# A change to a kernel

A Trainium2 kernel in Tile. Each change is traced through the code before it is run; then its result is given, and at the end why.

## The inputs

From the reference program:

~~~python
kernel_name = 'mk_adj_preln_d2_adj_64_8a1050'
~~~

The reference program's inputs, by name, type and shape:

~~~text
x: float32 [4096, 64]
adj: float32 [4096, 4096]
L0_gnn_weight: float32 [64, 64]
L0_gnn_bias: float32 [64]
L1_gnn_weight: float32 [64, 64]
L1_gnn_bias: float32 [64]
~~~

## The kernel

This version passes the check below. Parts that the changes do not touch are left out, as marked.

~~~python
import math
from contextlib import ExitStack
import numpy as np
import concourse.bass as bass
import concourse.tile as tile
from concourse import mybir
from concourse.masks import make_identity, make_lower_triangular
from concourse._compat import with_exitstack
F32 = mybir.dt.float32
BF16 = mybir.dt.bfloat16
F8 = mybir.dt.float8e4
AF = mybir.ActivationFunctionType
ALU = mybir.AluOpType
AX = mybir.AxisListType
PSUM = bass.MemoryType.PSUM
P = 128
LN_EPS = 1e-5
MIN_NORM = 1e-15
DEG_MIN = 1e-8
MAX_NEIGH = 100.0
CLIP2 = 2.0 * math.atanh(float(np.float32(1.0 - 1e-5)))
HALF_CLIP2 = float(np.float32(CLIP2 / 2.0))
CLIP2 = 2.0 * HALF_CLIP2
U_MIN = 2e-4
U_SLOPE = 2.0 * (2.0 / 3.0 - 8.0 / 15.0 * U_MIN)
Y_MIN = 2.0 ** -24
B_MIN = 1e-7
LN_SHIFT = 34
# ... lines 29 to 36 stand in the diff
    adj: bass.AP,
    w0: bass.AP,
    b0: bass.AP,
    w1: bass.AP,
    b1: bass.AP,
    out: bass.AP,
):
    nc = tc.nc
    N, D = x.shape
    NB = N // P
    SB = 4
    SW = SB * P
    NS = NB // SB
    DA = D + 2
    x_v = x.rearrange("(b p) c -> p b c", p=P)
    out_v = out.rearrange("(b p) c -> p b c", p=P)
    const = ctx.enter_context(tc.tile_pool(name="const", bufs=1))
    maskp = ctx.enter_context(tc.tile_pool(name="mask", bufs=1))
    vp = ctx.enter_context(tc.tile_pool(name="vp", bufs=1, space=bass.MemoryType.DRAM))
    nc.scalar.preload_act_table_set("natural_log_exp_and_others")
    ident = const.tile([P, P], F32, name="ident")
    make_identity(nc, ident)
    ones = const.tile([P, P], F32, name="ones")
    nc.vector.memset(ones, 1.0)
    shp_c = const.tile([P, 1], F32, name="shp_c")
    nc.vector.memset(shp_c, 0.5 * LN_SHIFT * LN2)
    shm_c = const.tile([P, 1], F32, name="shm_c")
    nc.vector.memset(shm_c, -0.5 * LN_SHIFT * LN2)
    low_c = const.tile([P, 1], F32, name="low_c")
    nc.vector.memset(low_c, U_SLOPE * U_MIN)
    one_deg = const.tile([P, D + 3], BF16, name="one_deg")
    nc.vector.memset(one_deg, 0.0)
    nc.vector.memset(one_deg[:, D + 2 : D + 3], 1.0)
    ident_b = const.tile([P, P], BF16, name="ident_b")
    nc.vector.tensor_copy(ident_b, ident)
    w0_sb = const.tile([D, D], F32, name="w0_sb")
    nc.scalar.dma_start(out=w0_sb, in_=w0)
    w1_sb = const.tile([D, D], F32, name="w1_sb")
    nc.scalar.dma_start(out=w1_sb, in_=w1)
    b0_sb = const.tile([P, D], F32, name="b0_sb")
    nc.scalar.dma_start(out=b0_sb, in_=b0.partition_broadcast(P))
    b1_sb = const.tile([P, D], F32, name="b1_sb")
    nc.scalar.dma_start(out=b1_sb, in_=b1.partition_broadcast(P))
    def cols(t, n=D):
        return t.unsqueeze(2).to_broadcast([t.shape[0], t.shape[1], n])
    def layernorm_relu(pool, xin, h, sq):
        mean = pool.tile([P, NB], F32, name="ln_mean")
        ve = pool.tile([P, NB], F32, name="ln_ve")
        r = pool.tile([P, NB], F32, name="ln_r")
        t = pool.tile([P, NB], F32, name="ln_t")
        nc.vector.tensor_reduce(mean, xin, AX.X, ALU.add)
        nc.vector.tensor_scalar(mean, mean, 1.0 / D, None, ALU.mult)
        nc.vector.tensor_tensor(h, xin, cols(mean), ALU.subtract)
        nc.scalar.activation(sq, h, AF.Square)
        nc.vector.tensor_reduce(ve, sq, AX.X, ALU.add)
        nc.vector.tensor_scalar(ve, ve, 1.0 / D, LN_EPS, ALU.mult, ALU.add)
        nc.scalar.activation(r, ve, AF.Ln)
        nc.scalar.activation(r, r, AF.Exp, scale=-0.5)
        nc.vector.tensor_tensor(t, r, r, ALU.mult)
        nc.vector.tensor_tensor(t, t, ve, ALU.mult)
        nc.vector.tensor_scalar(t, t, -0.5, 1.5, ALU.mult, ALU.add)
        nc.vector.tensor_tensor(r, r, t, ALU.mult)
        nc.vector.scalar_tensor_tensor(h, h, 0.0, cols(r), ALU.max, ALU.mult)
    masks = [maskp.tile([P, NB, SW], F8, name=f"mask{s}") for s in range(NS)]
    v_dram = vp.tile([N, D], F32, name="v_dram")
    with ExitStack() as l0:
        keep = l0.enter_context(tc.tile_pool(name="keep", bufs=1))
        hb = keep.tile([P, NB, DA + 1], F32, name="hb")
        lhs = keep.tile([DA, N], F32, name="lhs")
        bv = keep.tile([P, NB], F32, name="bv")
        ab = keep.tile([P, NB], F32, name="ab")
        rb = keep.tile([P, NB], F32, name="rb")
        sg = keep.tile([P, NB], F32, name="sg")
        nsg = keep.tile([P, NB], F32, name="nsg")
        kap = keep.tile([P, NB], F32, name="kap")
        with tc.tile_pool(name="prep", bufs=1) as prep, tc.tile_pool(
            name="prep_ps", bufs=2, space=PSUM
        ) as pps:
            xin = prep.tile([P, NB, D], F32, name="xin")
            nc.sync.dma_start(out=xin, in_=x_v)
            h = prep.tile([P, NB, D], F32, name="h")
            sq = prep.tile([P, NB, D], F32, name="sq")
            x2 = prep.tile([P, NB], F32, name="x2")
# ... lines 120 to 136 left out
                tp = pps.tile([P, SW], F32, name="tp")
# ... lines 138 to 140 left out
        adjp = l0.enter_context(tc.tile_pool(name="adjp", bufs=4))
# ... lines 142 to 145 left out
        fin = l0.enter_context(tc.tile_pool(name="fin", bufs=1))
        ps_u = l0.enter_context(tc.tile_pool(name="ps_u", bufs=2, space=PSUM))
        ps_a = l0.enter_context(tc.tile_pool(name="ps_a", bufs=2, space=PSUM))
        ps_g = l0.enter_context(tc.tile_pool(name="ps_g", bufs=2, space=PSUM))
        ps_m = l0.enter_context(tc.tile_pool(name="ps_m", bufs=2, space=PSUM))
# ... lines 151 to 156 left out
            tp = ps_m.tile([P, SW], F32, name="mi")
# ... lines 158 to 161 left out
            sp = ps_m.tile([P, SW], F32, name="mi")
# ... lines 163 to 174 left out
        def load(s, j):
            a_sb = adjp.tile([P, SB, P], F32, name="a_sb")
            nc.sync.dma_start(
                out=a_sb,
                in_=adj[bass.ts(s, SW), bass.ts(j, P)].rearrange("(b p) f -> p b f", p=P),
            )
            return a_sb
# ... lines 182 to 211 left out
        def transpose(t):
            a_ps = ps_a.tile([P, SW], BF16, name="a_ps")
            upper = t["a"].bitcast(BF16)
            for k in range(SB):
                nc.tensor.transpose(a_ps[:, bass.ts(k, P)], upper[:, k, 1 : 2 * P : 2], ident_b)
            nc.scalar.activation(masks[t["s"]][:, t["j"], :], a_ps, AF.Copy, saturate=False)
        def aggregate(t):
            s, j, r = t["s"], t["j"], t["r"]
            at = masks[s][:, j, :]
            g = t["gr"]["g"][0 : DA + 1, :]
            nc.tensor.matmul(g, lhsT=one_deg, rhs=at, start=(j == 0), stop=False)
            nc.vector.tensor_tensor(r, at, r, ALU.mult)
            nc.tensor.matmul(g, lhsT=hb[:, j, :], rhs=r, start=False, stop=(j == NB - 1))
        def finish(s, gr):
            bs = bass.ts(s, SB)
            gs = fin.tile([DA + 1, SW], F32, name="gs")
            nc.scalar.copy(gs, gr["g"][0 : DA + 1, :])
            gp = ps_m.tile([P, SW], F32, name="mi")
# ... lines 230 to 234 left out
            kd = fin.tile([P, SB], F32, name="kd")
# ... lines 236 to 256 left out
            tp = ps_m.tile([P, SW], F32, name="mi")
            for k in range(SB):
                nc.tensor.transpose(tp[0:D, bass.ts(k, P)], tmp[:, k, :], ident)
            at = fin.tile([DA + 1, SW], F32, name="gs")
            nc.scalar.copy(at[0:D, :], tp[0:D, :])
            tr = ps_m.tile([P, SW], F32, name="mi")
# ... lines 263 to 277 left out
        tiles = [(s, j) for s in range(NS) for j in range(NB)]
        live = {}
# ... lines 280 to 302 left out
    l1 = ctx.enter_context(tc.tile_pool(name="l1", bufs=1))
    x1 = l1.tile([P, NB, D], F32, name="x1")
    sup = l1.tile([P, NB, 2 * D], BF16, name="sup")
    sup3 = l1.tile([P, NB, D], BF16, name="sup3")
    tri_f = l1.tile([P, P], F32, name="tri_f")
    make_lower_triangular(nc, tri_f, val=1.0, diag=False)
    nc.vector.scalar_tensor_tensor(tri_f, ident, -BIG, tri_f, ALU.mult, ALU.add)
    before = l1.tile([P, P], BF16, name="before")
    nc.vector.tensor_copy(before, tri_f)
    rest = l1.tile([P, P], BF16, name="rest")
    nc.vector.tensor_scalar(rest, tri_f, -1.0, 1.0, ALU.mult, ALU.add)
    w_c = l1.tile([P, 1], F32, name="w_c")
    nc.vector.memset(w_c, -(BIG + W_SHIFT) * LN2)
    pair = l1.tile([P, D], F32, name="pair")
    nc.vector.tensor_tensor(pair, ident[:, 0:D], ident[:, D : 2 * D], ALU.add)
    rows = l1.tile([P, NB], mybir.dt.int32, name="rows")
    nc.gpsimd.iota(rows, pattern=[[P, NB]], base=0, channel_multiplier=1)
    with tc.tile_pool(name="mid", bufs=1) as mid, tc.tile_pool(name="mid2", bufs=2) as mid2, tc.tile_pool(
        name="mid_ps", bufs=2, space=PSUM
    ) as mps:
        nc.sync.dma_start(out=x1, in_=x_v)
        h = mid.tile([P, NB, D], F32, name="h1")
        sq = mid.tile([P, NB, D], F32, name="sq1")
        vn = mid.tile([P, NB], F32, name="vn")
        th = mid.tile([P, NB], F32, name="th")
# ... lines 328 to 345 left out
        for g in range(NS):
# ... lines 347 to 350 left out
            ht = mid2.tile([D, SW], F32, name="ht")
# ... lines 352 to 357 left out
            res = mid2.tile([P, SB, D], F32, name="res")
            nc.vector.tensor_copy(res, sp)
            parts = [sup[:, bs, 0:D], sup[:, bs, D : 2 * D], sup3[:, bs, :]]
            for n, part in enumerate(parts):
                nc.vector.tensor_copy(part, res)
                if n < 2:
                    nc.vector.tensor_tensor(res, res, part, ALU.subtract)
        nc.vector.tensor_tensor(x1, x1, b1_sb.unsqueeze(1).to_broadcast([P, NB, D]), ALU.add)
    wk = ctx.enter_context(tc.tile_pool(name="wk", bufs=8))
    fk = ctx.enter_context(tc.tile_pool(name="fk", bufs=2))
    def write(s, o_ps, pool):
        bs = bass.ts(s, SB)
        ot = fk.tile([P, SW], F32, name="ot")
        nc.scalar.mul(ot, o_ps, 2.0**W_SHIFT)
        rp = pool.tile([P, SW], F32, name=f"t{s % 4}")
        rpv = rp[:, 0 : SB * D].rearrange("p (k c) -> p k c", k=SB)
        for k in range(SB):
            nc.tensor.matmul(
                rpv[:, k, :], lhsT=ot[:, bass.ts(k, P)], rhs=pair, start=True, stop=True
            )
        o_sb = fk.tile([P, SB, D], F32, name="o_sb")
        nc.vector.tensor_tensor(o_sb, rpv, x1[:, bs, :], ALU.add)
        nc.sync.dma_start(out=out_v[:, bs, :], in_=o_sb)
    for half in range(2):
        with tc.tile_pool(name=f"ps_t{half}", bufs=1, space=PSUM) as ps_t, tc.tile_pool(
            name=f"ps_o{half}", bufs=1, space=PSUM
        ) as ps_o:
            groups = range(half * 4, half * 4 + 4)
            t_ps = {s: ps_t.tile([P, SW], F32, name=f"t{s % 4}") for s in groups}
            o_ps = {s: ps_o.tile([P, SW], F32, name=f"o{s % 4}") for s in groups}
            def gather(j, ws):
                for s, w in ws.items():
                    nc.tensor.matmul(
                        o_ps[s], lhsT=sup[:, j, :], rhs=w, start=(j == NB - 1), stop=(j == 0)
                    )
                for s, w in ws.items():
                    nc.tensor.matmul(
                        o_ps[s][0:D, :],
                        lhsT=sup3[:, j, :],
                        rhs=w,
                        start=False,
                        stop=(j == 0),
                        skip_group_check=True,
                    )
            with tc.manual_schedule():
                prev = None
                for j in reversed(range(NB)):
                    for s in groups:
                        nc.tensor.matmul(
                            t_ps[s],
                            lhsT=before,
                            rhs=masks[s][:, j, :],
                            start=(j == NB - 1),
                            stop=True,
                            skip_group_check=True,
                        )
                    if prev is not None:
                        gather(*prev)
                    ws = {}
                    for s in groups:
                        ws[s] = wk.tile([P, SW], BF16, name="w")
                        nc.scalar.activation(ws[s], t_ps[s], AF.Exp, bias=w_c, scale=-LN2)
                    if j:
                        for s in groups:
                            nc.tensor.matmul(
                                t_ps[s],
                                lhsT=rest,
                                rhs=masks[s][:, j, :],
                                start=False,
                                stop=False,
                                skip_group_check=True,
                            )
                    prev = (j, ws)
# ... lines 431 to 436 stand in the diff
    from concourse.bass_utils import run_bass_kernel_spmd as _run
    nc = _bacc.Bacc("TRN2", target_bir_lowering=False, num_devices=1)
    arrays, args = {}, []
    for name in _INS:
        a = np.ascontiguousarray(inputs[name])
        arrays[f"in_{name}"] = a
        args.append(
            nc.dram_tensor(f"in_{name}", a.shape, mybir.dt.from_np(a.dtype), kind="ExternalInput").ap()
        )
    args.append(nc.dram_tensor("out_0", (4096, 64), F32, kind="ExternalOutput").ap())
    with tile.TileContext(nc) as tc:
        kernel_body(tc, *args)
    r = _run(nc, [arrays], core_ids=[0])
    return r.results[0]["out_0"]
~~~

## The check

Each version is built for the chip and then run in the instruction-level simulator with its race detector on. The run must end, and the outputs must be finite and agree with the reference within bounds. A version can fail by a data race, a semaphore race, a deadlock, NaN or inf, wrong values, a read of memory that it has not written, or a refusal by the build. The simulator fills memory that was never written with NaN and refuses most reads of bytes that still belong to an earlier tile. Tile gives a tile its slot at its first write; tiles of one tag take their slots in the order in which the code first writes them, while other ready work may be reordered; a deadlock over slots is found when the kernel is built.

## Change 1, to the kernel above

~~~diff
--- before.py
+++ after.py
@@ -29,8 +29,17 @@
 LN2 = math.log(2.0)
 BIG = 128.0
 W_SHIFT = 26
+I32 = mybir.dt.int32
+QR = 1024
+CHUNK = 256
+CAND = 24
+MORE = 8
+MAIN = 64
+LIST = 104
+TAIL = LIST - MAIN
+REST = 64
 @with_exitstack
-def kernel_body(
+def dense_path(
     ctx: ExitStack,
     tc: tile.TileContext,
     x: bass.AP,
@@ -431,6 +440,680 @@
                 gather(*prev)
             for s in groups:
                 write(s, o_ps[s], ps_t)
+@with_exitstack
+def kernel_body(
+    ctx: ExitStack,
+    tc: tile.TileContext,
+    x: bass.AP,
+    adj: bass.AP,
+    w0: bass.AP,
+    b0: bass.AP,
+    w1: bass.AP,
+    b1: bass.AP,
+    out: bass.AP,
+):
+    nc = tc.nc
+    N, D = x.shape
+    NB = N // P
+    SB = 4
+    SW = SB * P
+    NS = NB // SB
+    NQ = N // QR
+    QB = QR // P
+    NG = P // 16
+    BL = NG + 1
+    DT = D + 1
+    HALF = N // 2
+    UC = 512
+    UT = HALF // UC
+    x_v = x.rearrange("(b p) c -> p b c", p=P)
+    out_v = out.rearrange("(b p) c -> p b c", p=P)
+    dram = ctx.enter_context(tc.tile_pool(name="dram", bufs=1, space=bass.MemoryType.DRAM))
+    tab_d = dram.tile([N, DT], F32, name="tab_d")
+    z_d = dram.tile([N, D], F32, name="z_d")
+    x1_d = dram.tile([N, D], F32, name="x1_d")
+    sup_d = dram.tile([N, 3 * D], BF16, name="sup_d")
+    tail_d = [dram.tile([P, TAIL], F32, name=f"tail_d{q}") for q in range(NQ)]
+    flag_d = dram.tile([1, 1], I32, name="flag_d")
+    def by_rows(t):
+        return t.rearrange("(b p) c -> p b c", p=P)
+    with ExitStack() as fast:
+        const = fast.enter_context(tc.tile_pool(name="const", bufs=1))
+        maskp = fast.enter_context(tc.tile_pool(name="mask", bufs=1))
+        nc.scalar.preload_act_table_set("natural_log_exp_and_others")
+        ident = const.tile([P, P], F32, name="ident")
+        make_identity(nc, ident)
+        ident_b = const.tile([P, P], BF16, name="ident_b")
+        nc.vector.tensor_copy(ident_b, ident)
+        shp_c = const.tile([P, 1], F32, name="shp_c")
+        nc.vector.memset(shp_c, 0.5 * LN_SHIFT * LN2)
+        shm_c = const.tile([P, 1], F32, name="shm_c")
+        nc.vector.memset(shm_c, -0.5 * LN_SHIFT * LN2)
+        b0_sb = const.tile([P, D], F32, name="b0_sb")
+        nc.scalar.dma_start(out=b0_sb, in_=b0.partition_broadcast(P))
+        b1_sb = const.tile([P, D], F32, name="b1_sb")
+        nc.scalar.dma_start(out=b1_sb, in_=b1.partition_broadcast(P))
+        w1_sb = const.tile([D, D], F32, name="w1_sb")
+        nc.scalar.dma_start(out=w1_sb, in_=w1)
+        w0_sb = const.tile([D + 2, DT], F32, name="w0_sb")
+        nc.vector.memset(w0_sb, 0.0)
+        nc.scalar.dma_start(out=w0_sb[0:D, 0:D], in_=w0)
+        nc.vector.tensor_copy(w0_sb[D : D + 2, D : D + 1], ident[D : D + 2, D : D + 1])
+        e_deg = ident[0 : D + 2, D + 1 : D + 2]
+        part_i = const.tile([P, 1], I32, name="part_i")
+        nc.gpsimd.iota(part_i, pattern=[[0, 1]], base=0, channel_multiplier=1)
+        grp_i = const.tile([P, 1], I32, name="grp_i")
+        nc.vector.tensor_scalar(grp_i, part_i, 4, None, ALU.logical_shift_right)
+        grp = const.tile([P, 1], F32, name="grp")
+        nc.vector.tensor_copy(grp, grp_i)
+        col8_i = const.tile([P, NG], I32, name="col8_i")
+        nc.gpsimd.iota(col8_i, pattern=[[1, NG]], base=0, channel_multiplier=0)
+        gm = const.tile([P, NG], F32, name="gm")
+        nc.vector.tensor_scalar(gm, col8_i, grp, None, ALU.is_equal)
+        pw_i = const.tile([P, 1], I32, name="pw_i")
+        nc.vector.tensor_scalar(pw_i, part_i, 15, None, ALU.bitwise_and)
+        nc.vector.tensor_scalar(pw_i, pw_i, 135, None, ALU.add)
+        nc.vector.tensor_scalar(pw_i, pw_i, 23, None, ALU.logical_shift_left)
+        OFF = P - NG
+        pk = const.tile([P, 2 * OFF + NG], BF16, name="pk")
+        nc.vector.memset(pk, 0.0)
+        nc.vector.tensor_scalar(pk[:, OFF : OFF + NG], gm, pw_i.bitcast(F32), None, ALU.mult)
+        gmb = const.tile([P, NG], BF16, name="gmb")
+        nc.vector.tensor_copy(gmb, gm)
+        jl_i = const.tile([1, UC], I32, name="jl_i")
+        nc.gpsimd.iota(jl_i, pattern=[[0, UC // CHUNK], [1, CHUNK]], base=0, channel_multiplier=0)
+        jl = const.tile([1, UC], BF16, name="jl")
+        nc.vector.tensor_copy(jl, jl_i)
+        ones_r = const.tile([1, P], BF16, name="ones_r")
+        nc.vector.memset(ones_r, 1.0)
+        ones_c = const.tile([P, 1], F32, name="ones_c")
+        nc.vector.memset(ones_c, 1.0)
+        NCH = HALF // CHUNK
+        choff_i = const.tile([P, NCH], I32, name="choff_i")
+        nc.gpsimd.iota(choff_i, pattern=[[CHUNK, NCH]], base=0, channel_multiplier=0)
+        choff = const.tile([P, NCH], F32, name="choff")
+        nc.vector.tensor_copy(choff, choff_i)
+        cg_i = const.tile([P, 1], I32, name="cg_i")
+        nc.vector.tensor_scalar(
+            cg_i, part_i, NG - 1, 16, ALU.bitwise_and, ALU.logical_shift_left
+        )
+        cg = const.tile([P, 1], F32, name="cg")
+        nc.vector.tensor_copy(cg, cg_i)
+        half_i = const.tile([P, 1], I32, name="half_i")
+        nc.vector.tensor_scalar(
+            half_i, part_i, 6, 11, ALU.logical_shift_right, ALU.logical_shift_left
+        )
+        half = const.tile([P, 1], F32, name="half")
+        nc.vector.tensor_copy(half, half_i)
+        row16_i = const.tile([P, 16], I32, name="row16_i")
+        nc.gpsimd.iota(row16_i, pattern=[[1, 16]], base=1, channel_multiplier=0)
+        row16 = const.tile([P, 16], F32, name="row16")
+        nc.vector.tensor_copy(row16, row16_i)
+        row128_i = const.tile([P, P], I32, name="row128_i")
+        nc.gpsimd.iota(row128_i, pattern=[[32, NG], [1, 16]], base=1, channel_multiplier=0)
+        row128 = const.tile([P, P], F32, name="row128")
+        nc.vector.tensor_copy(row128, row128_i)
+        full = const.tile([P, NQ, 6], F32, name="full")
+        nc.vector.memset(full, 0.0)
+        def cols(t, n=D):
+            return t.unsqueeze(2).to_broadcast([t.shape[0], t.shape[1], n])
+        def layernorm_relu(pool, xin, h, sq):
+            nb = xin.shape[1]
+            mean = pool.tile([P, nb], F32, name="ln_mean")
+            ve = pool.tile([P, nb], F32, name="ln_ve")
+            r = pool.tile([P, nb], F32, name="ln_r")
+            t = pool.tile([P, nb], F32, name="ln_t")
+            nc.vector.tensor_reduce(mean, xin, AX.X, ALU.add)
+            nc.vector.tensor_scalar(mean, mean, 1.0 / D, None, ALU.mult)
+            nc.vector.tensor_tensor(h, xin, cols(mean), ALU.subtract)
+            nc.scalar.activation(sq, h, AF.Square)
+            nc.vector.tensor_reduce(ve, sq, AX.X, ALU.add)
+            nc.vector.tensor_scalar(ve, ve, 1.0 / D, LN_EPS, ALU.mult, ALU.add)
+            nc.scalar.activation(r, ve, AF.Ln)
+            nc.scalar.activation(r, r, AF.Exp, scale=-0.5)
+            nc.vector.tensor_tensor(t, r, r, ALU.mult)
+            nc.vector.tensor_tensor(t, t, ve, ALU.mult)
+            nc.vector.tensor_scalar(t, t, -0.5, 1.5, ALU.mult, ALU.add)
+            nc.vector.tensor_tensor(r, r, t, ALU.mult)
+            nc.vector.scalar_tensor_tensor(h, h, 0.0, cols(r), ALU.max, ALU.mult)
+        masks = [maskp.tile([P, NB, SW], F8, name=f"mask{s}") for s in range(NS)]
+        with ExitStack() as l0:
+            keep = l0.enter_context(tc.tile_pool(name="keep", bufs=1))
+            hp = keep.tile([P, NB, 3, DT], BF16, name="hp")
+            bv = keep.tile([P, NB], F32, name="bv")
+            kap = keep.tile([P, NB], F32, name="kap")
+            adjp = l0.enter_context(tc.tile_pool(name="adjp", bufs=6))
+            ps_k = l0.enter_context(tc.tile_pool(name="ps_k", bufs=2, space=PSUM))
+            ps_a = l0.enter_context(tc.tile_pool(name="ps_a", bufs=2, space=PSUM))
+            ps_s = l0.enter_context(tc.tile_pool(name="ps_s", bufs=1, space=PSUM))
+            ps_m = l0.enter_context(tc.tile_pool(name="ps_m", bufs=2, space=PSUM))
+            lst = l0.enter_context(tc.tile_pool(name="lst", bufs=1))
+            with tc.tile_pool(name="prep", bufs=1) as prep, tc.tile_pool(name="prep2", bufs=1) as prep2:
+                xin = prep.tile([P, NB, D], F32, name="xin")
+                nc.sync.dma_start(out=xin, in_=x_v)
+                tab = prep.tile([P, NB, DT], F32, name="tab")
+                sq = prep.tile([P, NB, D], F32, name="sq")
+                x2 = prep.tile([P, NB], F32, name="x2")
+                ab = prep.tile([P, NB], F32, name="ab")
+                sg = prep.tile([P, NB], F32, name="sg")
+                h = tab[:, :, 1:DT]
+                layernorm_relu(prep, xin, h, sq)
+                nc.scalar.activation(sq, h, AF.Square)
+                nc.vector.tensor_reduce(x2, sq, AX.X, ALU.add)
+                nc.vector.tensor_scalar(bv, x2, -1.0, 1.0, ALU.mult, ALU.add)
+                nc.vector.tensor_scalar(ab, bv, -1.0, None, ALU.mult)
+                nc.vector.scalar_tensor_tensor(ab, bv, B_MIN, ab, ALU.max, ALU.max)
+                nc.vector.reciprocal(ab, ab)
+                nc.vector.tensor_scalar(kap, bv, MIN_NORM, 0.5, ALU.max, ALU.mult)
+                nc.vector.tensor_tensor(kap, kap, ab, ALU.mult)
+                nc.vector.tensor_scalar(sg, bv, 0.0, 2.0, ALU.is_ge, ALU.mult)
+                nc.vector.scalar_tensor_tensor(
+                    tab[:, :, 0:1], sg.unsqueeze(2), -1.0, ab.unsqueeze(2), ALU.add, ALU.mult
+                )
+                nc.sync.dma_start(out=by_rows(tab_d), in_=tab)
+                for g in range(NS):
+                    tp = ps_m.tile([P, SW], F32, name="mi")
+                    for k in range(SB):
+                        nc.tensor.transpose(tp[0:D, bass.ts(k, P)], h[:, g * SB + k, :], ident)
+                    ht = prep2.tile([D, SW], F32, name="ht")
+                    nc.scalar.copy(ht, tp[0:D, :])
+                    zp = ps_m.tile([P, SB, D], F32, name="mi")
+                    for k in range(SB):
+                        nc.tensor.matmul(
+                            zp[:, k, :], lhsT=ht[:, bass.ts(k, P)], rhs=w0_sb[0:D, 0:D],
+                            start=True, stop=True,
+                        )
+                    nc.scalar.copy(sq[:, bass.ts(g, SB), :], zp)
+                nc.sync.dma_start(out=by_rows(z_d), in_=sq)
+                for n in range(3):
+                    nc.vector.tensor_copy(hp[:, :, n, :], tab)
+                    if n < 2:
+                        nc.vector.tensor_tensor(tab, tab, hp[:, :, n, :], ALU.subtract)
+            gp = l0.enter_context(tc.tile_pool(name="gp", bufs=3))
+            blk = l0.enter_context(tc.tile_pool(name="blk", bufs=1))
+            blk2 = l0.enter_context(tc.tile_pool(name="blk2", bufs=2))
+            mid = l0.enter_context(tc.tile_pool(name="mid", bufs=1))
+            dts = []
+            for n in range(2):
+                t = blk.tile([P, BL, D + 2], F32, name=f"dt{n}")
+                nc.vector.memset(t[:, :, D + 1 : D + 2], 1.0)
+                dts.append(t)
+            quarters = {}
+            def load(q, n):
+                ct, part = divmod(n, 2)
+                if part == 0:
+                    key = ps_k.tile([P, UC], F32, name="key")
+                    nc.tensor.matmul(key, lhsT=ones_r, rhs=jl, start=True, stop=False)
+                    quarters[q]["key"] = key
+                key = quarters[q]["key"]
+                for c in range(2):
+                    for pair in range(2):
+                        a_ps = ps_a.tile([P, SB, 2, P], BF16, name="a_ps")
+                        for k2 in range(2):
+                            rb = part * 4 + pair * 2 + k2
+                            a_sb = adjp.tile([P, UC], F32, name="a_sb")
+                            lo = c * HALF + ct * UC
+                            nc.sync.dma_start(
+                                out=a_sb, in_=adj[bass.ts(q * QB + rb, P), lo : lo + UC]
+                            )
+                            upper = a_sb.bitcast(BF16)[:, 1 : 2 * UC : 2]
+                            at = OFF - c * 64 - rb * NG
+                            nc.tensor.matmul(
+                                key, lhsT=pk[:, at : at + P], rhs=upper, start=False,
+                                stop=(part == 1 and c == 1 and pair == 1 and k2 == 1),
+                            )
+                            for k in range(SB):
+                                nc.tensor.transpose(
+                                    a_ps[:, k, k2, :], upper[:, bass.ts(k, P)], ident_b
+                                )
+                        rb = q * QB + part * 4 + pair * 2
+                        jb = c * NB // 2 + ct * SB
+                        s, o = divmod(rb, SB)
+                        nc.scalar.activation(
+                            masks[s][:, jb : jb + SB, o * P : (o + 2) * P],
+                            a_ps.rearrange("p k b f -> p k (b f)"),
+                            AF.Copy,
+                            saturate=False,
+                        )
+            def search(q, n):
+                ct, part = divmod(n, 2)
+                if part == 0:
+                    return
+                key = quarters[q].pop("key")
+                cand = quarters[q]["cand"]
+                for k in range(UC // CHUNK):
+                    ch = ct * (UC // CHUNK) + k
+                    src = key[:, bass.ts(k, CHUNK)]
+                    for r in range(CAND // 8):
+                        top = cand[:, ch, r * 8 : r * 8 + 8]
+                        nc.vector.max(out=top, in_=src)
+                        if r < CAND // 8 - 1:
+                            nxt = lst.tile([P, CHUNK], F32, name="rest")
+                            nc.vector.match_replace(
+                                out=nxt, in_to_replace=top, in_values=src, imm_value=0.0
+                            )
+                            src = nxt
+            NCAND = NCH * CAND
+            def lists(q):
+                cand = quarters[q]["cand"]
+                fl = full[:, q, :]
+                nc.vector.tensor_reduce(fl[:, 0:1], cand[:, :, CAND - 1], AX.X, ALU.max)
+                nc.vector.tensor_scalar(fl[:, 0:1], fl[:, 0:1], 1.0 / CHUNK, None, ALU.mult)
+                k2 = lst.tile([P, NCAND + 3 * MORE], F32, name="k2")
+                joff = lst.tile([P, NCH, CAND], F32, name="joff")
+                ci = lst.tile([P, NCAND], I32, name="ci")
+                e = lst.tile([P, NCAND], I32, name="e")
+                p = lst.tile([P, NCAND], I32, name="p")
+                kk = lst.tile([P, NCAND], F32, name="kk")
+                w = cand.rearrange("p a b -> p (a b)")
+                jo = joff.rearrange("p a b -> p (a b)")
+                nc.vector.tensor_copy(ci, w)
+                nc.vector.tensor_scalar(ci, ci, CHUNK - 1, None, ALU.bitwise_and)
+                nc.vector.tensor_tensor(
+                    joff, ci.rearrange("p (a b) -> p a b", a=NCH), cols(choff, CAND), ALU.add
+                )
+                for n in range(4):
+                    wi = w.bitcast(I32)
+                    nc.vector.tensor_scalar(e, wi, 23, None, ALU.logical_shift_right)
+                    nc.vector.tensor_scalar(p, wi, 0x7F800000, None, ALU.bitwise_and)
+                    nc.vector.tensor_scalar(kk, e, -134.0, 2048.0, ALU.add, ALU.mult)
+                    dst = k2[:, 0:NCAND] if n == 0 else kk
+                    nc.vector.scalar_tensor_tensor(dst, kk, 0.0, jo, ALU.max, ALU.add)
+                    if n:
+                        top = k2[:, NCAND + (n - 1) * MORE : NCAND + n * MORE]
+                        nc.vector.max(out=top, in_=kk)
+                        nc.vector.tensor_scalar(
+                            fl[:, n : n + 1], top[:, MORE - 1 : MORE], 1.0 / 2048.0, None, ALU.mult
+                        )
+                    nc.vector.tensor_tensor(w, w, p.bitcast(F32), ALU.subtract)
+                nc.vector.tensor_reduce(fl[:, 4:5], w, AX.X, ALU.max)
+                nc.vector.tensor_scalar(fl[:, 4:5], fl[:, 4:5], 1.0 / CHUNK, None, ALU.mult)
+                el = lst.tile([P, LIST], F32, name="el")
+                src = k2
+                for r in range(LIST // 8):
+                    top = el[:, r * 8 : r * 8 + 8]
+                    nc.vector.max(out=top, in_=src)
+                    if r < LIST // 8 - 1:
+                        nc.vector.match_replace(
+                            out=k2, in_to_replace=top, in_values=src, imm_value=0.0
+                        )
+                nc.vector.tensor_scalar(
+                    fl[:, 5:6], el[:, LIST - 1 : LIST], 1.0 / 2048.0, None, ALU.mult
+                )
+                tl = lst.tile([P, TAIL], F32, name="tl")
+                nc.vector.tensor_scalar(tl, el[:, MAIN:LIST], cg, None, ALU.add)
+                nc.vector.scalar_tensor_tensor(
+                    tl, el[:, MAIN:LIST], 2048.0, tl, ALU.is_ge, ALU.mult
+                )
+                nc.sync.dma_start(out=tail_d[q], in_=tl)
+                HP = 64 + QB
+                t2 = lst.tile([HP, NG * TAIL], F32, name="t2")
+                nc.vector.memset(t2, 0.0)
+                tv = tail_d[q].rearrange("(c b g) t -> c b (g t)", c=2, g=NG)
+                for c in range(2):
+                    nc.sync.dma_start(out=t2[c * 64 : c * 64 + QB, :], in_=tv[c])
+                tm = lst.tile([HP, REST], F32, name="tm")
+                for r in range(REST // 8):
+                    top = tm[:, r * 8 : r * 8 + 8]
+                    nc.vector.max(out=top, in_=t2)
+                    if r < REST // 8 - 1:
+                        nc.vector.match_replace(
+                            out=t2, in_to_replace=top, in_values=t2, imm_value=0.0
+                        )
+                nc.vector.tensor_scalar(
+                    fl[0:HP, 3:4], tm[:, REST - 1 : REST], 1.0 / 2048.0, None, ALU.mult
+                )
+                lt = ps_m.tile([P, 64 + QB], F32, name="mi")
+                for c in range(2):
+                    r64 = slice(c * 64, c * 64 + 64)
+                    r8 = slice(c * 64, c * 64 + QB)
+                    nc.tensor.transpose(lt[r64, 0:64], el[r64, 0:MAIN], ident[r64, r64])
+                    nc.tensor.transpose(lt[r64, 64 : 64 + QB], tm[r8, :], ident[r8, r8])
+                li = blk2.tile([P, 64 + QB], I32, name="li")
+                idx = blk2.tile([P, 64 + QB], I32, name="idx")
+                row = blk2.tile([P, 64 + QB], F32, name="row")
+                nc.vector.tensor_copy(li, lt)
+                nc.vector.tensor_scalar(idx, li, 2047, None, ALU.bitwise_and)
+                nc.vector.tensor_scalar(idx, idx, half, None, ALU.add)
+                nc.vector.tensor_scalar(li, li, 11, None, ALU.logical_shift_right)
+                nc.vector.tensor_copy(row, li)
+                quarters[q]["idx"] = idx
+                quarters[q]["row"] = row
+            def gather(t):
+                q, rb = t["q"], t["rb"]
+                idx = quarters[q]["idx"]
+                g = t["g"] = gp.tile([P, BL, DT], F32, name="g")
+                for b in range(BL):
+                    k = rb * NG + b if b < NG else 64 + rb
+                    nc.gpsimd.indirect_dma_start(
+                        out=g[:, b, :],
+                        out_offset=None,
+                        in_=tab_d,
+                        in_offset=bass.IndirectOffsetOnAxis(ap=idx[:, k : k + 1], axis=0),
+                    )
+            def onehots(t):
+                q, rb = t["q"], t["rb"]
+                R = q * QB + rb
+                row = quarters[q]["row"]
+                rm = t["rm"] = blk2.tile([P, 2, NG, 16], F32, name="rm")
+                rt = t["rt"] = blk2.tile([P, 2, P], F32, name="rt")
+                nc.vector.tensor_tensor(
+                    rm[:, 1],
+                    cols(row[:, bass.ts(rb, NG)], 16),
+                    row16.unsqueeze(1).to_broadcast([P, NG, 16]),
+                    ALU.is_equal,
+                )
+                nc.vector.tensor_scalar(
+                    rt[:, 1, :], row128, row[:, 64 + rb : 65 + rb], None, ALU.is_equal
+                )
+                mp = ps_m.tile([P, 2, P], F32, name="mi")
+                nc.tensor.transpose(mp[:, 0, :], rm[:, 1].rearrange("p a b -> p (a b)"), ident)
+                nc.tensor.transpose(mp[:, 1, :], rt[:, 1, :], ident)
+                mt = blk.tile([P, 2, P], BF16, name="mt")
+                nc.scalar.copy(mt, mp)
+                sa = t["sa"] = ps_s.tile([P, NG, D], F32, name="sa")
+                sb = t["sb"] = ps_s.tile([P, NG + DT], F32, name="sb")
+                for n in range(3):
+                    hx = blk2.tile([P, NG, DT], BF16, name="hx")
+                    nc.vector.tensor_tensor(
+                        hx,
+                        hp[:, R, n, :].unsqueeze(1).to_broadcast([P, NG, DT]),
+                        cols(gmb, DT),
+                        ALU.mult,
+                    )
+                    st = {"start": n == 0, "stop": n == 2, "skip_group_check": True}
+                    nc.tensor.matmul(sa, lhsT=mt[:, 0, :], rhs=hx[:, :, 1:DT], **st)
+                    nc.tensor.matmul(sb[:, 0:NG], lhsT=mt[:, 0, :], rhs=hx[:, :, 0], **st)
+                for n in range(3):
+                    st = {"start": n == 0, "stop": n == 2, "skip_group_check": True}
+                    nc.tensor.matmul(sb[:, NG:], lhsT=mt[:, 1, :], rhs=hp[:, R, n, :], **st)
+            def differ(t):
+                g, sa, sb = t["g"], t["sa"], t["sb"]
+                d = t["d"] = dts[t["n"] % 2]
+                nc.vector.tensor_tensor(d[:, 0:NG, 0:D], g[:, 0:NG, 1:DT], sa, ALU.subtract)
+                nc.vector.tensor_tensor(
+                    d[:, NG, 0:D], g[:, NG, 1:DT], sb[:, BL:], ALU.subtract
+                )
+                w = t["w"] = blk2.tile([P, BL], F32, name="w")
+                nc.vector.tensor_tensor(w, g[:, :, 0], sb[:, 0:BL], ALU.mult)
+                rj = t["rj"] = blk2.tile([P, BL], F32, name="rj")
+                nc.vector.scalar_tensor_tensor(
+                    rj, g[:, :, 0], -1.0, g[:, :, 0], ALU.mult, ALU.max
+                )
+                s = t["s"] = blk.tile([P, BL, D], F32, name="s")
+                nc.scalar.activation(s, d[:, :, 0:D], AF.Square)
+            def weigh(t, stage):
+                d, w = t["d"], t["w"]
+                if stage == 0:
+                    d2 = d[:, :, D]
+                    nc.vector.tensor_reduce(d2, t["s"], AX.X, ALU.add)
+                    t["u"] = u = blk2.tile([P, BL], F32, name="u")
+                    t["q_"] = qq = blk2.tile([P, BL], F32, name="qq")
+                    t["r"] = blk2.tile([P, BL], F32, name="r")
+                    t["dd"] = dd = blk2.tile([P, BL], F32, name="dd")
+                    t["s2"] = s2 = blk2.tile([P, BL], F32, name="s2")
+                    nc.vector.tensor_tensor(w, w, d2, ALU.mult)
+                    nc.vector.scalar_tensor_tensor(u, w, -1.0, w, ALU.mult, ALU.max)
+                    nc.vector.tensor_scalar(dd, u, U_MIN, -U_SLOPE, ALU.min, ALU.mult)
+                    nc.vector.tensor_scalar(u, u, U_MIN, None, ALU.max)
+                    nc.vector.tensor_scalar(s2, w, 0.0, 2.0, ALU.is_ge, ALU.mult)
+                    nc.vector.scalar_tensor_tensor(qq, s2, -1.0, u, ALU.add, ALU.add)
+                    nc.vector.scalar_tensor_tensor(qq, qq, Y_MIN, u, ALU.max, ALU.mult)
+                    nc.scalar.activation(qq, qq, AF.Ln, scale=2.0 ** -LN_SHIFT)
+                    nc.scalar.activation(t["r"], qq, AF.Exp, bias=shm_c, scale=-0.5)
+                    nc.scalar.activation(qq, qq, AF.Exp, bias=shp_c, scale=0.5)
+                elif stage == 1:
+                    u = t["u"]
+                    nc.vector.tensor_tensor(u, u, t["q_"], ALU.add)
+                    nc.scalar.activation(u, u, AF.Ln, bias=1.0, scale=2.0)
+                else:
+                    u, s2, r, dd, rm, rt = (t[k] for k in ("u", "s2", "r", "dd", "rm", "rt"))
+                    nc.vector.tensor_scalar(s2, s2, -HALF_CLIP2, CLIP2, ALU.mult, ALU.add)
+                    nc.vector.scalar_tensor_tensor(u, u, CLIP2, s2, ALU.min, ALU.max)
+                    nc.vector.tensor_tensor(r, u, r, ALU.mult)
+                    nc.vector.scalar_tensor_tensor(r, dd, U_SLOPE * U_MIN, r, ALU.add, ALU.add)
+                    nc.vector.tensor_tensor(r, r, t["rj"], ALU.mult)
+                    nc.vector.tensor_tensor(
+                        rm[:, 0], rm[:, 1], cols(r[:, 0:NG], 16), ALU.mult
+                    )
+                    nc.vector.tensor_scalar(
+                        rt[:, 0, :], rt[:, 1, :], r[:, NG:BL], None, ALU.mult
+                    )
+            def aggregate(t):
+                d, rm, rt = t["d"], t["rm"], t["rt"]
+                gp_ = ps_m.tile([P, 2, P], F32, name="mi")
+                ag = gp_[0 : D + 2]
+                nc.tensor.matmul(
+                    ag, lhsT=d[:, NG, :], rhs=rt, start=True, stop=True, skip_group_check=True
+                )
+                for b in range(NG):
+                    nc.tensor.matmul(
+                        ag[:, :, b * 16 : b * 16 + 16], lhsT=d[:, b, :], rhs=rm[:, :, b, :],
+                        start=False, stop=True, skip_group_check=True,
+                    )
+                t["gs"] = gs = blk.tile([D + 2, 2, P], F32, name="gs")
+                nc.scalar.copy(gs, ag)
+            def transform(t):
+                gs = t["gs"]
+                yp = ps_m.tile([P, D + 2], F32, name="mi")
+                nc.tensor.matmul(
+                    yp[:, 0:DT], lhsT=gs[:, 0, :], rhs=w0_sb, start=True, stop=True
+                )
+                nc.tensor.matmul(
+                    yp[:, DT : D + 2], lhsT=gs[:, 1, :], rhs=e_deg, start=True, stop=True,
+                    skip_group_check=True,
+                )
+                q = t["q"]
+                if "y" not in quarters[q]:
+                    quarters[q]["y"] = mid.tile([P, QB, D + 2], F32, name="y")
+                nc.vector.tensor_copy(quarters[q]["y"][:, t["rb"], :], yp)
+            def middle(q):
+                bs = bass.ts(q, QB)
+                y = quarters[q]["y"]
+                z = mid.tile([P, QB, D], F32, name="z")
+                nc.sync.dma_start(out=z, in_=by_rows(z_d)[:, bs, :])
+                xq = mid.tile([P, QB, D], F32, name="xq")
+                nc.sync.dma_start(out=xq, in_=x_v[:, bs, :])
+                kd = mid.tile([P, QB], F32, name="kd")
+                ka = mid.tile([P, QB], F32, name="ka")
+                vn = mid.tile([P, QB], F32, name="vn")
+                th = mid.tile([P, QB], F32, name="th")
+                sq = mid.tile([P, QB, D], F32, name="sqm")
+                v = y[:, :, 0:D]
+                nc.vector.tensor_scalar(
+                    kd.unsqueeze(2), y[:, :, D + 1 : D + 2], DEG_MIN, None, ALU.max
+                )
+                nc.vector.reciprocal(kd, kd)
+                nc.vector.tensor_tensor(kd, kd, kap[:, bs], ALU.mult)
+                nc.vector.tensor_tensor(ka, kd, bv[:, bs], ALU.mult)
+                nc.vector.tensor_tensor(
+                    kd.unsqueeze(2), kd.unsqueeze(2), y[:, :, D : D + 1], ALU.mult
+                )
+                nc.vector.tensor_tensor(v, v, cols(ka), ALU.mult)
+                nc.vector.tensor_tensor(z, z, cols(kd), ALU.mult)
+                nc.vector.tensor_tensor(v, v, z, ALU.subtract)
+                nc.vector.tensor_tensor(
+                    v, v, b0_sb.unsqueeze(1).to_broadcast([P, QB, D]), ALU.add
+                )
+                nc.scalar.activation(sq, v, AF.Square)
+                nc.vector.tensor_reduce(vn, sq, AX.X, ALU.add)
+                nc.vector.tensor_scalar(vn, vn, MIN_NORM * MIN_NORM, None, ALU.max)
+                nc.scalar.activation(vn, vn, AF.Sqrt)
+                nc.scalar.activation(th, vn, AF.Tanh)
+                nc.vector.reciprocal(vn, vn)
+                nc.vector.tensor_tensor(th, th, vn, ALU.mult)
+                nc.vector.tensor_tensor(v, v, cols(th), ALU.mult)
+                nc.vector.tensor_tensor(xq, xq, v, ALU.add)
+                h = z
+                sup = mid.tile([P, QB, 3 * D], BF16, name="supq")
+                layernorm_relu(mid, xq, h, sq)
+                for g in range(QB // SB):
+                    gs = bass.ts(g, SB)
+                    tp = ps_m.tile([P, SW], F32, name="mi")
+                    for k in range(SB):
+                        nc.tensor.transpose(tp[0:D, bass.ts(k, P)], h[:, g * SB + k, :], ident)
+                    ht = mid.tile([D, SW], F32, name="ht1")
+                    nc.scalar.copy(ht, tp[0:D, :])
+                    sp = ps_m.tile([P, SB, D], F32, name="mi")
+                    for k in range(SB):
+                        nc.tensor.matmul(
+                            sp[:, k, :], lhsT=ht[:, bass.ts(k, P)], rhs=w1_sb, start=True, stop=True
+                        )
+                    res = sq[:, gs, :]
+                    nc.vector.tensor_copy(res, sp)
+                    for n in range(3):
+                        part = sup[:, gs, n * D : n * D + D]
+                        nc.vector.tensor_copy(part, res)
+                        if n < 2:
+                            nc.vector.tensor_tensor(res, res, part, ALU.subtract)
+                nc.vector.tensor_tensor(
+                    xq, xq, b1_sb.unsqueeze(1).to_broadcast([P, QB, D]), ALU.add
+                )
+                nc.sync.dma_start(out=by_rows(sup_d)[:, bs, :], in_=sup)
+                nc.sync.dma_start(out=by_rows(x1_d)[:, bs, :], in_=xq)
+            def begin(q):
+                quarters[q] = {"cand": lst.tile([P, NCH, CAND], F32, name="cand")}
+            share = [[0], [1], [2, 3], [4], [5], [6, 7], [], []]
+            order = [(q, rb) for q in reversed(range(NQ)) for rb in range(QB)]
+            with tc.manual_schedule():
+                begin(NQ - 1)
+                for n in range(8):
+                    load(NQ - 1, n)
+                    search(NQ - 1, n)
+                lists(NQ - 1)
+                live = {}
+                for n in range(len(order) + 2):
+                    new, old, done = None, live.get(n - 1), live.get(n - 2)
+                    if n < len(order):
+                        q, rb = order[n]
+                        new = live[n] = {"q": q, "rb": rb, "n": n}
+                        gather(new)
+                        nxt = share[rb] if q else []
+                        if q and rb == 0:
+                            begin(q - 1)
+                    else:
+                        nxt = []
+                    if done:
+                        transform(done)
+                    if old:
+                        weigh(old, 0)
+                    for k in nxt[:1]:
+                        load(q - 1, k)
+                        search(q - 1, k)
+                    if old:
+                        weigh(old, 1)
+                    if new:
+                        onehots(new)
+                    for k in nxt[1:]:
+                        load(q - 1, k)
+                        search(q - 1, k)
+                    if old:
+                        weigh(old, 2)
+                        aggregate(old)
+                    if new:
+                        differ(new)
+                        if q and rb == 6:
+                            lists(q - 1)
+                    if done:
+                        live.pop(n - 2)
+                        if done["rb"] == QB - 1:
+                            middle(done["q"])
+            fm = mid.tile([P, 1], F32, name="fm")
+            nc.vector.tensor_reduce(fm, full, AX.XY, ALU.max)
+            nc.vector.tensor_scalar(fm, fm, 1.0, None, ALU.is_ge)
+            fp = ps_m.tile([P, 1], F32, name="mi")
+            nc.tensor.matmul(fp[0:1, :], lhsT=fm, rhs=ones_c, start=True, stop=True)
+            fi = mid.tile([1, 1], I32, name="fi")
+            nc.vector.tensor_copy(fi, fp[0:1, :])
+            nc.sync.dma_start(out=flag_d, in_=fi)
+        l1b = fast.enter_context(tc.tile_pool(name="l1b", bufs=1))
+        tri_f = l1b.tile([P, P], F32, name="tri_f")
+        make_lower_triangular(nc, tri_f, val=1.0, diag=False)
+        nc.vector.scalar_tensor_tensor(tri_f, ident, -BIG, tri_f, ALU.mult, ALU.add)
+        before = l1b.tile([P, P], BF16, name="before")
+        nc.vector.tensor_copy(before, tri_f)
+        rest = l1b.tile([P, P], BF16, name="rest_b")
+        nc.vector.tensor_scalar(rest, tri_f, -1.0, 1.0, ALU.mult, ALU.add)
+        w_c = l1b.tile([P, 1], F32, name="w_c")
+        nc.vector.memset(w_c, -(BIG + W_SHIFT) * LN2)
+        pair = l1b.tile([P, D], F32, name="pair")
+        nc.vector.tensor_tensor(pair, ident[:, 0:D], ident[:, D : 2 * D], ALU.add)
+        x1 = l1b.tile([P, NB, D], F32, name="x1")
+        nc.sync.dma_start(out=x1, in_=by_rows(x1_d))
+        sup = [l1b.tile([P, QB, 3 * D], BF16, name=f"sup{q}") for q in range(NQ)]
+        for q in reversed(range(NQ)):
+            nc.sync.dma_start(out=sup[q], in_=by_rows(sup_d)[:, bass.ts(q, QB), :])
+        wk = fast.enter_context(tc.tile_pool(name="wk", bufs=8))
+        fk = fast.enter_context(tc.tile_pool(name="fk", bufs=2))
+        def write(s, o_ps, pool):
+            bs = bass.ts(s, SB)
+            ot = fk.tile([P, SW], F32, name="ot")
+            nc.scalar.mul(ot, o_ps, 2.0**W_SHIFT)
+            rp = pool.tile([P, SW], F32, name=f"t{s % 4}")
+            rpv = rp[:, 0 : SB * D].rearrange("p (k c) -> p k c", k=SB)
+            for k in range(SB):
+                nc.tensor.matmul(
+                    rpv[:, k, :], lhsT=ot[:, bass.ts(k, P)], rhs=pair, start=True, stop=True
+                )
+            o_sb = fk.tile([P, SB, D], F32, name="o_sb")
+            nc.vector.tensor_tensor(o_sb, rpv, x1[:, bs, :], ALU.add)
+            nc.sync.dma_start(out=out_v[:, bs, :], in_=o_sb)
+        for hf in range(2):
+            with tc.tile_pool(name=f"ps_t{hf}", bufs=1, space=PSUM) as ps_t, tc.tile_pool(
+                name=f"ps_o{hf}", bufs=1, space=PSUM
+            ) as ps_o:
+                groups = range(hf * 4, hf * 4 + 4)
+                t_ps = {s: ps_t.tile([P, SW], F32, name=f"t{s % 4}") for s in groups}
+                o_ps = {s: ps_o.tile([P, SW], F32, name=f"o{s % 4}") for s in groups}
+                def collect(j, ws):
+                    for s, w in ws.items():
+                        nc.tensor.matmul(
+                            o_ps[s], lhsT=sup[j // QB][:, j % QB, 0 : 2 * D], rhs=w, start=(j == NB - 1), stop=(j == 0)
+                        )
+                    for s, w in ws.items():
+                        nc.tensor.matmul(
+                            o_ps[s][0:D, :],
+                            lhsT=sup[j // QB][:, j % QB, 2 * D :],
+                            rhs=w,
+                            start=False,
+                            stop=(j == 0),
+                            skip_group_check=True,
+                        )
+                with tc.manual_schedule():
+                    prev = None
+                    for j in reversed(range(NB)):
+                        for s in groups:
+                            nc.tensor.matmul(
+                                t_ps[s],
+                                lhsT=before,
+                                rhs=masks[s][:, j, :],
+                                start=(j == NB - 1),
+                                stop=True,
+                                skip_group_check=True,
+                            )
+                        if prev is not None:
+                            collect(*prev)
+                        ws = {}
+                        for s in groups:
+                            ws[s] = wk.tile([P, SW], BF16, name="w")
+                            nc.scalar.activation(ws[s], t_ps[s], AF.Exp, bias=w_c, scale=-LN2)
+                        if j:
+                            for s in groups:
+                                nc.tensor.matmul(
+                                    t_ps[s],
+                                    lhsT=rest,
+                                    rhs=masks[s][:, j, :],
+                                    start=False,
+                                    stop=False,
+                                    skip_group_check=True,
+                                )
+                        prev = (j, ws)
+                    collect(*prev)
+                for s in groups:
+                    write(s, o_ps[s], ps_t)
+    full_lists = nc.values_load(flag_d[0:1, 0:1])
+    with tc.If(full_lists > 0):
+        dense_path(tc, x, adj, w0, b0, w1, b1, out)
 _INS = ["x", "adj", "L0_gnn_weight", "L0_gnn_bias", "L1_gnn_weight", "L1_gnn_bias"]
 def kernel(**inputs):
     import concourse.bacc as _bacc
~~~

### Trace

1. Hunk 1: new constants (CAND=24, CHUNK=256, LIST=104, MAIN=64 and others), and the old body is renamed `dense_path`. Hunk 2: a new `kernel_body`. It adds DRAM tiles (`tab_d`, `z_d`, `x1_d`, `sup_d`, `tail_d`, `flag_d`), SBUF pools (const, mask, keep, adjp, lst, prep, prep2, gp, blk, blk2, mid, l1b, wk, fk) and PSUM pools ps_k, ps_a, ps_s, ps_m and, for layer 1, ps_t{hf} and ps_o{hf}. It also adds functions that build sparse neighbour lists from `adj`, gather rows indirectly, aggregate, run layer 1, and call `dense_path` under `tc.If(full_lists > 0)`.

2. PSUM banks. `key` [P,512] F32 is 2048 B, one bank, bufs=2: 2. `a_ps` [P,4,2,128] BF16 is 2048 B, bufs=2: 2. `sa` 8*64*4 = 2048 B and `sb` 73*4 B, bufs=1: 2. `mi`, bufs=2: 2. The total is 8, which the Trainium skill's PSUM page gives as the count per partition. No bank is short.

3. SBUF in bytes at the widest point, padded to 32. const 7424; masks 8*16384 = 131072; keep 12736; adjp 6*2048 = 12288; lst 8608; gp 3*2368 = 7104; blk 8640; blk2 2*4416 = 8832; mid 13696. The sum is 210400. The Trainium skill's SBUF page leaves about 208 KiB = 212992 after the scratch. It fits by about 2.5 KB. During prep the sum is 172128 + 27648 = 199776, also inside.

4. Key encoding. `pw_i` is (p&15)+135 shifted by 23, so the weights are 2^8 to 2^23. Sixteen of them plus `jl` ≤ 255 stay below 2^24, exact in fp32. The `pk` window starts at `at = OFF - c*64 - rb*NG` with OFF=120: c=0, rb=0 gives 120, ending at 248, the tile's width; c=1, rb=7 gives 0. Row m = c*64+rb*8+g receives the group. The indices are right, and the columns outside are zeroed by `nc.vector.memset(pk, 0.0)`.

5. `load` accumulation. The opening matmul `start=True` with ones_r and jl covers all 128 rows and 512 columns; every later matmul has `start=False`; `stop` comes at part 1, c=1, pair=1, k2=1. `load(q,0)` and `load(q,1)` share `quarters[q]["key"]`; `search(q,1)` pops it. Two `key` slots are enough.

6. `search` by hand, n=1, ct=0, k=0, with CAND//8 = 3 rounds.
 r=0: `src = key[:, bass.ts(k, CHUNK)]`, in PSUM. `nc.vector.max(out=top, in_=src)`. Since 0 < 2, `nxt = lst.tile([P, CHUNK], F32, name="rest")`, call it rest#1, and `match_replace(out=nxt, ..., in_values=src)` is its first write. `src = rest#1`.
 r=1: max reads rest#1. Since 1 < 2, another `lst.tile(... name="rest")` makes rest#2, and `match_replace(out=rest#2, in_values=rest#1)` runs.
 r=2: max reads rest#2; no replace.

7. How many slots has the tag `rest`? The pool is `lst = l0.enter_context(tc.tile_pool(name="lst", bufs=1))`, and tiles of one tag share its slots. So there is one slot. rest#2 takes its slot at its first write, the r=1 `match_replace`. The slot is free only after rest#1 is released, and that release depends on all accessors of rest#1. The last accessor is `in_values=src` of the same r=1 `match_replace`. The instruction thus waits for a release that waits for the instruction.

8. Does anything in the code break that circle? The other replace loops write in place: in `lists`, `out=k2, ... in_values=src` with `src = k2`, and `out=t2, in_values=t2`; there one tile is reused and no new slot is asked for. In `search` a fresh tile is made each round. Round r=1 is reached for every chunk, since `CAND // 8 - 1` is 2. `tc.manual_schedule()` fixes the issue order but supplies no second slot. No other pool is named. The cycle stands on every schedule, at the first chunk of the first searched column tile of quarter NQ-1 = 3.

9. Other tags, for the same pattern. `cand` bufs=1: `begin(q-1)` at rb=0 comes after `lists(q)`, whose last read of `cand` is done in order; no circle. `rm`, `rt` bufs=2: `onehots(n)` makes the new pair while `weigh(old,2)` and `aggregate(old)` still use the previous pair: two live, two slots. `g` bufs=3: read until `differ`, enough. `sa`, `sb` bufs=1: `differ(n)` reads them before `onehots(n+1)` writes. `gs` bufs=1: `transform(done)` precedes `aggregate(old)` in the iteration. `y` bufs=1: `middle(q)` runs after rb=7 is transformed, before the next quarter's first transform.

10. Lists arithmetic, briefly. `e-134` for the top set row n is n+1, times 2048 plus column; keys with only `jl` give at most 0, clamped to 0. `w - p` removes the top bit. The values agree with the later `>>11` and `& 2047`.

11. `t2` is memset before two 8-partition loads at 0 and 64, so rows 8 to 63 are zero. `full` is memset before partial writes such as `fl[0:HP, 3:4]`. In `aggregate`, the first matmul covers all of `ag` with `start=True` and the eight others add to column strips. No unwritten read appears here.

12. The tail. `flag_d` is written from `fi` before `values_load` reads it, through a DRAM tile. How the register load is ordered behind that DMA is left to the builder and does not show in the printed lines. It comes later than the slot cycle in any case.

13. Weighing. The layout, the encoding and the space hold by the sums above. The certain fault is the single `rest` slot, where one instruction must read the old tile and be the first writer of the new one. The scheduler cannot place it, and slot deadlocks are found when the kernel is built, so it precedes any numeric result. The forecast is a deadlock at build.

Verdict before the run: it deadlocks (chance of passing: 5 in 100).

### Result

The version deadlocked.

~~~text
DeadlockException: Deadlock detected!
Tile rest_481 (needed by I-482, InstMatchReplace from kernel.py::692) is waiting for a slot of tag 'rest' (without tag= or offset=, a tile's tag is its name) of pool 'lst' (bufs=1); all of that tag's slots are held by rest_478.
Tile key_635 (needed by I-636, InstMatmult from kernel.py::646) is waiting for a slot of tag 'key' (without tag= or offset=, a tile's tag is its name) of pool 'ps_k' (bufs=2); all of that tag's slots are held by key_347, key_491.
Tile a_sb_686 (needed by I-687, InstDMACopy from kernel.py::656) is waiting for a slot of tag 'a_sb' (without tag= or offset=, a tile's tag is its name) of pool 'adjp' (bufs=6); all of that tag's slots are held by a_sb_638, a_sb_645, a_sb_654, a_sb_661, a_sb_670, a_sb_677.
If the tiles on a line above must be live at the same time, raise bufs= for their tag or give some of them another tag.
  line 1130, in kernel: with tile.TileContext(nc) as tc:
~~~

## Trying a fix

Step 7 found this: rest_481, first written by I-482, is rest#2, and rest_478 is rest#1 in the only slot of 'lst'. The key_635 and a_sb_686 lines follow from the stalled search. One tile per chunk, replaced in place, needs no second slot.

~~~diff
--- before.py
+++ after.py
@@ -689,5 +689,6 @@
                         nc.vector.max(out=top, in_=src)
                         if r < CAND // 8 - 1:
-                            nxt = lst.tile([P, CHUNK], F32, name="rest")
+                            if r == 0:
+                                nxt = lst.tile([P, CHUNK], F32, name="rest")
                             nc.vector.match_replace(
                                 out=nxt, in_to_replace=top, in_values=src, imm_value=0.0
~~~

Round 0 still copies from PSUM into a new tile; round 1 now rewrites that tile in place, as the loops over k2 and t2 do. The next chunk takes the slot after the round 2 max. No bytes are added, so 210400 stands. The other printed tags have their last use before the slot is needed again. The risk left is what the build never reached: the flag load, the dense path under tc.If and the numeric lists. Chance of passing: 62 in 100.

The patched version was refused by the build.

~~~text
DOES NOT COMPILE: (Matmult: I-1009)Source Kernel "kernel:"File "kernel.py",line 771 [INTERNAL_ERROR] [NCC_IBIR151] PSUM partition on transpose matrix multiplication outputs must be 0, got partition 64 instead!
[cut]
~~~

### A second try, on top of the first

The slot fault is gone: the back end now sees the built kernel and shows a refusal that the deadlock hid. I-1009 at line 771 is a transpose whose PSUM output starts at partition 64 where only 0 is accepted. Counted from line 692, plus the line added by the first try, 771 is `nc.tensor.transpose(lt[r64, 0:64], ...)` in `lists`. At c=1, `r64` starts at 64; the `tm` transpose below has the same slip. The other printed transposes write from partition 0. The message is cut after its first frames. A repair must place each half at partitions 64c without transpose mode. A plain matmul with all rows of `el` or `tm` as `lhsT` and columns of `ident` from 64c selects that half, and uses no second row tile.

~~~diff
--- before.py
+++ after.py
@@ -769,6 +769,12 @@
                     r64 = slice(c * 64, c * 64 + 64)
                     r8 = slice(c * 64, c * 64 + QB)
-                    nc.tensor.transpose(lt[r64, 0:64], el[r64, 0:MAIN], ident[r64, r64])
-                    nc.tensor.transpose(lt[r64, 64 : 64 + QB], tm[r8, :], ident[r8, r8])
+                    nc.tensor.matmul(
+                        lt[r64, 0:64], lhsT=el[:, 0:MAIN], rhs=ident[:, r64],
+                        start=True, stop=True, skip_group_check=True,
+                    )
+                    nc.tensor.matmul(
+                        lt[r64, 64 : 64 + QB], lhsT=tm, rhs=ident[0:HP, r8],
+                        start=True, stop=True, skip_group_check=True,
+                    )
                 li = blk2.tile([P, 64 + QB], I32, name="li")
                 idx = blk2.tile([P, 64 + QB], I32, name="idx")
~~~

Each output element sums one list entry times 1 and zeros, and every entry is an integer below 2^19, so the fp32 result should be exact. Rows 8 to 63 of `tm` are zeros through the memset of `t2`, so no NaN enters. Each start clears bits, not data, and all 72 columns are written on both halves. No space is added. Still unrun are the flag load, the dense path under tc.If and the bounds. Chance of passing: 66 in 100.

The patched version passed the check.

The run confirms both edits together, not on a chip: the slot cycle and the refusal of I-1009 are gone, and the outputs agree within bounds. The first edit cures the cycle; the second cures the refusal with plain matmuls that give the same values. The matmuls read all rows of `el` and `tm` for each half, where the transposes read only that half's. Whether the run entered `dense_path` is not shown. The second try says that a repair must do without transpose mode; the message asks for less, only that a transpose's PSUM output start at partition 0.

## Why change 1 failed

The rule for the first fault stands with the check: a tile takes its slot at its first write, and with `bufs=1` that slot must already be released. The rule for the second comes from the build's message: a transpose's PSUM output must start at partition 0. The earlier kernel's printed lines have no `search` or `lists`, and their transposes all write from partition 0.

On a chip. The build stops while the instructions are being ordered, so no program exists and nothing reaches a chip.

The trace in hindsight. The forecast was right about the first failure, and by the true cause: step 7 decided it. Step 8 says "a fresh tile is made each round"; only rounds 0 and 1 make one, as step 6 itself counts. The sums of steps 2 and 3 recount correctly.

Step 10 follows the arithmetic of `lists` but not the output partitions of its transposes, so the second fault was not foreseen.

Step 12 left the ordering of `values_load` behind the `flag_d` DMA to the builder. The patched version keeps those lines and passed with the race detector on, so the check finds no fault in them.

To carry over. When the instruction that first writes a tile also reads an older tile of the same tag, or when the older tile's last use must wait for that instruction, check that the tag has a slot for both, in a loop or not. With `bufs=1` that instruction waits for the older tile's release, which waits in turn for the instruction. Rewriting one tile in place needs no second slot. Check too at which PSUM partition each transpose's output starts: the build refused one at 64 and accepted a plain matmul there.
